# A change to a kernel

A Trainium2 kernel in Tile. Each change is traced through the code before it is run; then its result is given, and at the end why.

## The reference

~~~python
import numpy as np
import jax
import jax.numpy as jnp
def _softmax(x, axis=-1):
    return jax.nn.softmax(x, axis=axis)
def _gelu(x):
    return jax.nn.gelu(x, approximate=True)
def _silu(x):
    return jax.nn.silu(x)
def _sigmoid(x):
    return jax.nn.sigmoid(x)
def _layernorm(x, axis=-1, eps=1e-05):
    m = jnp.mean(x, axis=axis, keepdims=True)
    v = jnp.var(x, axis=axis, keepdims=True)
    return (x - m) / jnp.sqrt(v + eps)
def _scatter_add(tgt, idx, src, axis=0):
    return tgt.at[idx].add(src)
def _segment_sum(src, seg, n):
    return jax.ops.segment_sum(src, seg, n)
kernel_name = 'mk_gnn_preln_d1_gnn_r8_ce48a6'
def setup_inputs(seed: int=0):
    np.random.seed(seed)
    _w = jnp.asarray
    def _rec_inputs():
        import jax
        import jax.numpy as jnp
        _gk = jax.random.key(seed)
        x = -0.000202 + 1 * jax.random.normal(jax.random.fold_in(_gk, 1), (12500, 128), jnp.float32)
        src = jax.random.randint(jax.random.fold_in(_gk, 2), (400000,), 0, 12500, jnp.int32)
        dst = jax.random.randint(jax.random.fold_in(_gk, 3), (400000,), 0, 12500, jnp.int32)
        _o = jnp.argsort(dst, stable=True)
        src = src[_o]
        dst = dst[_o]
        edge_attr_32 = 0.000196303 + 1.00016 * jax.random.normal(jax.random.fold_in(_gk, 11), (400000, 32), jnp.float32)
        return (x, src, dst, edge_attr_32)
    x, src, dst, edge_attr_32 = _rec_inputs()
    def _L0_gnn_setup():
        import jax, jax.numpy as jnp
        import numpy as np
        N, E = (6250, 100000)
        ND, ED, OD = (128, 32, 128)
        key = jax.random.key(seed)
        ks = jax.random.split(key, 12)
        inp = {'x': jax.random.normal(ks[0], (N, ND), dtype=jnp.float32), 'ei': jax.random.randint(ks[1], (2, E), 0, N, dtype=jnp.int64), 'ea': jax.random.normal(ks[2], (E, ED), dtype=jnp.float32), 'w1': jax.random.normal(ks[3], (2 * ND + ED, OD), dtype=jnp.float32) / np.sqrt(2 * ND + ED), 'b1': jnp.zeros((OD,), dtype=jnp.float32), 'w2': jax.random.normal(ks[4], (OD, OD), dtype=jnp.float32) / np.sqrt(OD), 'b2': jnp.zeros((OD,), dtype=jnp.float32), 'w_ih': jax.random.normal(ks[5], (OD, 3 * ND), dtype=jnp.float32) / np.sqrt(OD), 'b_ih': jnp.zeros((3 * ND,), dtype=jnp.float32), 'w_hh': jax.random.normal(ks[6], (ND, 3 * ND), dtype=jnp.float32) / np.sqrt(ND), 'b_hh': jnp.zeros((3 * ND,), dtype=jnp.float32)}
        return inp
    _L0_gnn_all = _L0_gnn_setup()
    _L0_gnn_in = {k: v for k, v in _L0_gnn_all.items() if k in ('w1', 'b1', 'w2', 'b2', 'w_ih', 'b_ih', 'w_hh', 'b_hh')}
    del _L0_gnn_all
    return {'x': x, 'src': src, 'dst': dst, 'edge_attr_32': edge_attr_32, 'L0_gnn_w1': _L0_gnn_in['w1'], 'L0_gnn_b1': _L0_gnn_in['b1'], 'L0_gnn_w2': _L0_gnn_in['w2'], 'L0_gnn_b2': _L0_gnn_in['b2'], 'L0_gnn_w_ih': _L0_gnn_in['w_ih'], 'L0_gnn_b_ih': _L0_gnn_in['b_ih'], 'L0_gnn_w_hh': _L0_gnn_in['w_hh'], 'L0_gnn_b_hh': _L0_gnn_in['b_hh']}
def reference(x, src, dst, edge_attr_32, L0_gnn_w1, L0_gnn_b1, L0_gnn_w2, L0_gnn_b2, L0_gnn_w_ih, L0_gnn_b_ih, L0_gnn_w_hh, L0_gnn_b_hh):
    import jax
    import jax.numpy as jnp
    def _L0_gnn_ref(x, ei, ea, w1, b1, w2, b2, w_ih, b_ih, w_hh, b_hh):
        import jax, jax.numpy as jnp
        import numpy as np
        N, E = (6250, 100000)
        ND, ED, OD = (128, 32, 128)
        s, d = (ei[0], ei[1])
        h = jnp.concatenate([x[s], x[d], ea], axis=-1)
        m = jax.nn.relu(h @ w1 + b1) @ w2 + b2
        agg = jax.ops.segment_sum(m, d, num_segments=x.shape[0])
        gi = agg @ w_ih + b_ih
        gh = x @ w_hh + b_hh
        i_r, i_z, i_n = jnp.split(gi, 3, axis=-1)
        h_r, h_z, h_n = jnp.split(gh, 3, axis=-1)
        r = jax.nn.sigmoid(i_r + h_r)
        z = jax.nn.sigmoid(i_z + h_z)
        n = jnp.tanh(i_n + r * h_n)
        return (1.0 - z) * n + z * x
    edge_index = jnp.stack([src, dst])
    h = jnp.maximum(_layernorm(x, axis=-1), 0.0)
    x = x + _L0_gnn_ref(h, edge_index, edge_attr_32, L0_gnn_w1, L0_gnn_b1, L0_gnn_w2, L0_gnn_b2, L0_gnn_w_ih, L0_gnn_b_ih, L0_gnn_w_hh, L0_gnn_b_hh)
    return x
_drawn_inputs = setup_inputs
def setup_inputs(seed=0):
    import zlib
    import numpy as np
    out = dict(_drawn_inputs(seed))
    spreads = {'L0_gnn_b1': (0.0, 0.1),
     'L0_gnn_b2': (0.0, 0.1),
     'L0_gnn_b_ih': (0.0, 0.766),
     'L0_gnn_b_hh': (0.0, 0.8)}
    factors = {}
    for name, (base, spread) in spreads.items():
        noise = np.random.default_rng([zlib.crc32(name.encode()), seed]).standard_normal(out[name].shape)
        drawn = base * np.exp(spread * noise) if base else spread * noise
        out[name] = jnp.asarray(drawn.astype(out[name].dtype))
    for name, factor in factors.items():
        out[name] = (out[name] * factor).astype(out[name].dtype)
    return out
~~~

## The kernel

This version passes the check below.

~~~python
from contextlib import ExitStack
import concourse.bass as bass
import concourse.tile as tile
from concourse import mybir
from concourse._compat import with_exitstack
from concourse.masks import make_identity
F32 = mybir.dt.float32
F16 = mybir.dt.float16
I32 = mybir.dt.int32
U8 = mybir.dt.uint8
BF16 = mybir.dt.bfloat16
ET = mybir.EngineType
AF = mybir.ActivationFunctionType
ALU = mybir.AluOpType
AX = mybir.AxisListType
N, E, D, DE = 12500, 400000, 128, 32
T = E // 128
SUP = 20
GRP = 4
GPS = SUP // GRP
SUP0 = T % SUP
NS = T // SUP + 1
W = 128 - DE
V = 36
LAST = N - W
NT = -(-N // 128)
NFULL = N // 128
BAT = (4,) + (8,) * 11 + (NFULL - 92, 1)
RAW = 20
GBUFS = 19
EARLY = 11
PLACE = 8
LOAD = 32
STEP = {"act": 4, "dve": 4, "sp": 2}
SPREAD = {"act": 30, "dve": 46, "sp": 12}
NR = 12672
H_AT = 16512
SCALE = 16.0
ROW = 512
FREE, HOLD = -1, -2
@with_exitstack
def tile_gnn(ctx: ExitStack, tc: tile.TileContext, x, src, srcT, dstT, eaT, w1, b1, w2T, b2,
             wih, bih, whh, bhh, out):
    nc = tc.nc
    ctx.enter_context(tc.manual_schedule())
    const = ctx.enter_context(tc.tile_pool(name="const", bufs=1))
    hT_all = const.tile([128, N], F32, name="hT_all")
    h_bytes = hT_all.bitcast(U8)
    gp = ctx.enter_context(tc.tile_pool(name="gp", bufs=GBUFS))
    p2 = ctx.enter_context(tc.tile_pool(name="p2", bufs=2))
    p4 = ctx.enter_context(tc.tile_pool(name="p4", bufs=8))
    p3i = ctx.enter_context(tc.tile_pool(name="p3i", bufs=3))
    early = ExitStack()
    ge = early.enter_context(tc.tile_pool(name="ge", bufs=EARLY, side="right"))
    ps2 = ctx.enter_context(tc.tile_pool(name="ps2", bufs=2, space=bass.MemoryType.PSUM))
    ps1 = ctx.enter_context(tc.tile_pool(name="ps1", bufs=1, space=bass.MemoryType.PSUM))
    dram = ctx.enter_context(tc.tile_pool(name="dram", bufs=1, space=bass.MemoryType.DRAM))
    groups = []
    def tiles(k):
        return (0 if k == 0 else SUP0 + (k - 1) * SUP, SUP0 + k * SUP)
    for k in range(NS):
        t, end = tiles(k)
        while t < end:
            n = min(GRP, end - t)
            groups.append((k, t, n))
            t += n
    NG = len(groups)
    first = {}
    last = {}
    for g, (k, t, n) in enumerate(groups):
        first.setdefault(k, g)
        last[k] = g
    JOBS0 = 2 * EARLY + GBUFS
    BEGIN = {"act": JOBS0, "dve": JOBS0, "sp": JOBS0}
    mode, order = {}, {}
    for m, n in SPREAD.items():
        order[m] = []
    for m, n in SPREAD.items():
        lo = BEGIN[m] + 30
        for i in range(n):
            g = lo + int((i + 0.5) * (NG - 4 - lo) / n)
            while g in mode:
                g += 1
            mode[g] = m
            order[m].append(g)
    CH = PLACE * SUP
    src_i = {}
    def indices(c):
        if c * CH < T:
            n = min(CH, T - c * CH)
            src_i[c] = p3i.tile([128, CH], I32, name="src_i")
            nc.sync.dma_start(src_i[c][:, :n], srcT[:, c * CH:c * CH + n])
    indices(0)
    NPL = -(-NS // PLACE)
    dst_i = {}
    def dst_tile(c):
        if c >= NPL:
            return
        t0, t1 = tiles(c * PLACE)[0], tiles(min(NS, (c + 1) * PLACE) - 1)[1]
        dst_i[c] = p3i.tile([128, PLACE * SUP], I32, name="dst_i", bufs=2)
        nc.sync.dma_start(dst_i[c][:, :t1 - t0], dstT[:, t0:t1])
    ident = const.tile([128, 128], F32, name="ident")
    make_identity(nc, ident)
    ident_bf = const.tile([128, 128], BF16, name="ident_bf")
    nc.vector.tensor_copy(ident_bf, ident)
    unscale = const.tile([128, 128], F16, name="unscale")
    nc.vector.tensor_scalar(unscale, ident, 1.0 / SCALE, None, op0=ALU.mult)
    iota = const.tile([128, V], F16, name="iota")
    nc.gpsimd.iota(iota, pattern=[[1, V]], base=0, channel_multiplier=0,
                   allow_small_or_imprecise_dtypes=True)
    A = dram.tile([N, 2 * D], F16, name="A")
    stats = [dram.tile([NT * 128, 1], F32, name=f"stats{i}") for i in range(2)]
    S = dram.tile([NR, D + 1], F32, name="S")
    G = {}
    def early_group(g):
        return g < EARLY or EARLY + GBUFS <= g < 2 * EARLY + GBUFS
    taker, rings = {}, {True: [], False: []}
    for g in range(NG):
        if g not in mode:
            ring = rings[early_group(g)]
            size = EARLY if early_group(g) else GBUFS
            taker[g] = ring[-size] if len(ring) >= size else -1
            ring.append(g)
    def gather(g):
        if g >= NG:
            return
        if g in mode:
            return
        k, t0, n = groups[g]
        pool = ge if early_group(g) else gp
        G[g] = pool.tile([128, GRP, D], F32, name="G")
        table = x if g < RAW else A
        rows = G[g] if g < RAW else G[g].bitcast(F16)
        for j in range(n):
            c, i = divmod(t0 + j, CH)
            nc.gpsimd.indirect_dma_start(
                out=rows[:, j, :], out_offset=None, in_=table,
                in_offset=bass.IndirectOffsetOnAxis(ap=src_i[c][:, i:i + 1], axis=0))
    for g in range(RAW):
        gather(g)
    def sub(k, j):
        shift = max(0, tiles(k)[0] * 128 * N // E - LAST)
        return min(max(j * GRP * 128 * N // E - 8 + shift, 0), W - V)
    offs = const.tile([128, 2, SUP], F32, name="offs")
    OHB = [[const.tile([128, GRP, W], F32, name=f"OH{j}_{i}") for i in range(2)]
           for j in range(GPS)]
    for j in range(GPS):
        for i, k in enumerate((1, NS - 1)):
            nc.vector.memset(offs[:, i, j * GRP:(j + 1) * GRP], float(sub(k, j)))
            nc.vector.memset(OHB[j][i], 0.0)
    w1a = const.tile([128, D], F32, name="w1a")
    nc.scalar.dma_start(w1a, w1[0:128, :])
    eps = const.tile([128, 1], F32, name="eps")
    nc.vector.memset(eps, 1e-5)
    ones = const.tile([1, 128], F32, name="ones")
    nc.vector.memset(ones, 1.0)
    brow = const.tile([33, 512], F32, name="brow")
    nc.vector.memset(brow, 0.0)
    TOT = [const.tile([128, 2 * W], F32, name=f"TOT{i}") for i in range(2)]
    DEG = [const.tile([33, 2 * W], F32, name=f"DEG{i}") for i in range(2)]
    for i in range(2):
        nc.vector.memset(TOT[i], 0.0)
        nc.vector.memset(DEG[i], 0.0)
        nc.vector.memset(DEG[i][32:33, :W], 1.0)
    def bn(pool, xs, P, n):
        b = pool.tile([128, SUP, 6], F32, name="bn")
        mv = pool.tile([128, SUP, 2], F32, name="mv")
        for j in range(n):
            nc.vector.bn_stats(b[:P, j, :], xs(j))
        for j in range(n):
            nc.vector.bn_aggr(mv[:P, j, :], b[:P, j, :])
        return mv
    def bn_sqrt(pool, mv, P, n):
        s = pool.tile([128, SUP], F32, name="s")
        nc.scalar.activation(s[:P, :n], mv[:P, :n, 1], AF.Sqrt, bias=eps[:P, :])
        return mv, s
    def bn_fin(pool, st, mvs, P, n):
        mv, s = mvs
        y = pool.tile([128, SUP], F32, name="y")
        nc.vector.reciprocal(y[:P, :n], s[:P, :n])
        v = pool.tile([128, SUP], F32, name="v")
        nc.vector.tensor_scalar(v[:P, :n], mv[:P, :n, 1], 1e-5, -0.5, op0=ALU.add, op1=ALU.mult)
        nc.vector.tensor_tensor(v[:P, :n], v[:P, :n], y[:P, :n], op=ALU.mult)
        nc.vector.tensor_tensor(v[:P, :n], v[:P, :n], y[:P, :n], op=ALU.mult)
        nc.vector.scalar_tensor_tensor(st[:P, :n, 0], v[:P, :n], 1.5, y[:P, :n],
                                       op0=ALU.add, op1=ALU.mult)
        nc.vector.scalar_tensor_tensor(st[:P, :n, 1], mv[:P, :n, 0], -1.0, st[:P, :n, 0],
                                       op0=ALU.mult, op1=ALU.mult)
    def relu_norm(o, xi, st):
        nc.scalar.activation(o, xi, AF.Relu, bias=st[:, 1:2], scale=st[:, 0:1])
    st_all = const.tile([128, NT, 2], F32, name="st_all")
    nc.vector.memset(st_all[:, NFULL, :], 0.0)
    with tc.tile_pool(name="pp", bufs=3) as pp:
        bats = [(sum(BAT[:b]), n) for b, n in enumerate(BAT)]
        xs = {}
        def PB(b):
            return 128 if bats[b][0] < NFULL else N - NFULL * 128
        def nodes(t, i0, n, P):
            return t[i0 * 128:i0 * 128 + n * P, :].rearrange("(i p) f -> p i f", p=P)
        def load(b):
            if b < len(bats):
                i0, n = bats[b]
                P = PB(b)
                xs[b] = pp.tile([128, 8, D], F32, name="xs", bufs=5)
                nc.sync.dma_start(xs[b][:P, :n, :], nodes(x, i0, n, P))
        mvs, asb = {}, {}
        def stat(b):
            if b < len(bats):
                i0, n = bats[b]
                mvs[b] = bn(pp, lambda j: xs[b][:PB(b), j, :], PB(b), n)
        def sqr(b):
            if b < len(bats):
                mvs[b] = bn_sqrt(pp, mvs[b], PB(b), bats[b][1])
        def fin(b):
            if b < len(bats):
                i0, n = bats[b]
                bn_fin(pp, st_all[:, i0:i0 + n, :], mvs.pop(b), PB(b), n)
        for b in range(5):
            load(b)
        w1b = const.tile([128, D], F32, name="w1b")
        nc.sync.dma_start(w1b, w1[128:256, :])
        wih_s = const.tile([128, 3 * D], F32, name="wih_s")
        nc.sync.dma_start(wih_s, wih)
        whh_s = const.tile([128, 3 * D], F32, name="whh_s")
        nc.sync.dma_start(whh_s, whh)
        w2T_s = const.tile([128, D], F32, name="w2T_s")
        nc.sync.dma_start(w2T_s, w2T)
        b2_s = const.tile([128, 1], F32, name="b2_s")
        nc.sync.dma_start(b2_s, b2.rearrange("(f o) -> f o", o=1))
        rows = const.tile([1, 6 * D + D], F32, name="rows")
        nc.sync.dma_start(rows[:, 0:384], bih.rearrange("(o f) -> o f", o=1))
        nc.sync.dma_start(rows[:, 384:768], bhh.rearrange("(o f) -> o f", o=1))
        nc.sync.dma_start(rows[:, 768:896], b1.rearrange("(o f) -> o f", o=1))
        RW = []
        for i in range(3):
            r = const.tile([128, D], F32, name=f"RW{i}")
            nc.sync.dma_start(r[W:128, :], w1[256:288, :])
            RW.append(r)
        indices(1)
        base_d = const.tile([1, NS - 1], I32, name="base_d")
        nc.sync.dma_start(base_d, dstT[0:1, SUP0::SUP])
        dst_tile(0)
        stat(0)
        sqr(0)
        fin(0)
        stat(1)
        sqr(1)
        chunks = [(b, c) for b, (i0, n) in enumerate(bats) for c in range(0, n, 4)]
        def chunk(q):
            b, c = chunks[q]
            i0, n = bats[b]
            return b, i0, c, min(n, c + 4), PB(b), (i0 + c) * 128
        pts, pas = {}, {}
        NC = len(chunks)
        for q in range(NC + 3):
            if q < NC:
                b, i0, c, e, P, n0 = chunk(q)
                if c == 0:
                    stat(b + 2)
                    fin(b + 1)
            if 1 <= q <= NC:
                b, i0, c, e, P, n0 = chunk(q - 1)
                pts[q - 1] = ps2.tile([128, 512], F32, name="oh")
                for j in range(c, e):
                    nc.tensor.transpose(pts[q - 1][:, (j - c) * P:(j - c + 1) * P],
                                        xs[b][:P, j, :], ident[:P, :P])
                if e == bats[b][1]:
                    load(b + 5)
            if q >= 3:
                b, i0, c, e, P, n0 = chunk(q - 3)
                if c == 0:
                    asb[b] = pp.tile([128, 8, 2 * D], F16, name="asb", bufs=2)
                hi, lo = asb[b][:P, c:e, :D], asb[b][:P, c:e, D:]
                pa = pas.pop(q - 3)[:P, :e - c, :]
                nc.scalar.activation(hi, pa, AF.Copy, scale=SCALE)
            if q < NC:
                b, i0, c, e, P, n0 = chunk(q)
                for j in range(c, e):
                    relu_norm(xs[b][:P, j, :], xs[b][:P, j, :], st_all[:P, i0 + j, :])
                if e == bats[b][1]:
                    sqr(b + 2)
            if 1 <= q <= NC:
                b, i0, c, e, P, n0 = chunk(q - 1)
                copy = nc.scalar.copy if q % 4 == 0 else nc.vector.tensor_copy
                copy(hT_all[:, n0:n0 + (e - c) * P], pts.pop(q - 1)[:, :(e - c) * P])
            if q >= 3:
                b, i0, c, e, P, n0 = chunk(q - 3)
                nc.vector.scalar_tensor_tensor(lo, pa, SCALE, hi, op0=ALU.mult,
                                               op1=ALU.subtract)
                if e == bats[b][1]:
                    nc.sync.dma_start(nodes(A, i0, e, P), asb[b][:P, :e, :])
            if 2 <= q <= NC + 1:
                b, i0, c, e, P, n0 = chunk(q - 2)
                pas[q - 2] = ps2.tile([128, GRP, D], F32, name="pre")
                for j in range(c, e):
                    nc.tensor.matmul(pas[q - 2][:P, j - c, :],
                                     hT_all[:, n0 + (j - c) * P:n0 + (j - c + 1) * P], w1a,
                                     start=True, stop=True)
        pt = ps2.tile([128, 512], F32, name="oh")
        stT = pp.tile([NT, 2, 128], F32, name="stT", bufs=1)
        for i in range(2):
            nc.tensor.transpose(pt[:NT, i * 128:(i + 1) * 128], st_all[:, :, i], ident)
        nc.vector.tensor_copy(stT.rearrange("i c p -> i (c p)"), pt[:NT, :256])
        for i in range(2):
            nc.sync.dma_start(stats[i].rearrange("(i p) o -> i (p o)", p=128), stT[:, i, :])
    p3 = ctx.enter_context(tc.tile_pool(name="p3", bufs=3, reuse_waits="tile"))
    base_f = const.tile([1, NS], F32, name="base_f")
    nc.vector.tensor_copy(base_f[:, 1:], base_d)
    nc.vector.memset(base_f[:, 0:1], 0.0)
    nc.vector.tensor_scalar(base_f, base_f, float(LAST), 0.0, op0=ALU.min, op1=ALU.max)
    base_i = const.tile([1, NS], I32, name="base_i")
    nc.vector.tensor_copy(base_i, base_f)
    base_b = const.tile([128, NS], F32, name="base_b")
    pm = ps1.tile([128, 512], F32, name="misc")
    nc.tensor.matmul(pm[:, :NS], ones, base_f, start=True, stop=True)
    nc.vector.tensor_copy(base_b, pm[:, :NS])
    dloc = const.tile([128, T], F16, name="dloc")
    lim = const.tile([128, 2, NPL], F32, name="lim")
    def place(c):
        if c >= NPL:
            return
        k0, k1 = c * PLACE, min(NS, (c + 1) * PLACE)
        t0, t1 = tiles(k0)[0], tiles(k1 - 1)[1]
        df = p2.tile([128, PLACE * SUP], F32, name="dst_f")
        nc.vector.tensor_copy(df[:, :t1 - t0], dst_i.pop(c)[:, :t1 - t0])
        if k0 == 0:
            nc.vector.tensor_copy(dloc[:, :SUP0], df[:, :SUP0])
        kb = max(k0, 1)
        tb = tiles(kb)[0]
        nc.vector.tensor_tensor(
            dloc[:, tb:t1].rearrange("p (k t) -> p k t", t=SUP),
            df[:, tb - t0:t1 - t0].rearrange("p (k t) -> p k t", t=SUP),
            base_b[:, kb:k1, None].to_broadcast([128, k1 - kb, SUP]), op=ALU.subtract)
        if k0 == 0:
            nc.vector.tensor_tensor(dloc[:, :SUP0], dloc[:, :SUP0], offs[:, 0, :SUP0],
                                    op=ALU.subtract)
        ke = min(k1, NS - 1)
        te = tb + (ke - kb) * SUP
        v = dloc[:, tb:te].rearrange("p (k t) -> p k t", t=SUP)
        nc.vector.tensor_tensor(v, v, offs[:, 0:1, :].to_broadcast([128, ke - kb, SUP]),
                                op=ALU.subtract)
        if ke < k1:
            nc.vector.tensor_tensor(dloc[:, te:t1], dloc[:, te:t1], offs[:, 1, :],
                                    op=ALU.subtract)
        nc.vector.tensor_reduce(lim[:, 0, c:c + 1], dloc[:, t0:t1], AX.X, ALU.max)
        nc.vector.tensor_reduce(lim[:, 1, c:c + 1], dloc[:, t0:t1], AX.X, ALU.min)
    place(0)
    dst_tile(1)
    b1b = const.tile([128, D], F32, name="b1b")
    pm = ps1.tile([128, 512], F32, name="nd")
    nc.tensor.matmul(pm[:, :D], ones, rows[:, 768:896], start=True, stop=True)
    nc.vector.tensor_copy(b1b, pm[:, :D])
    w2ih = const.tile([128, 3 * D], F32, name="w2ih")
    delta_r = const.tile([1, NS - 1], F32, name="delta_r")
    delta_c = const.tile([1, NS - 1], F32, name="delta_c")
    delta_i = const.tile([1, NS - 1], I32, name="delta_i")
    def node_setup():
        nc.vector.tensor_tensor(delta_r, base_f[:, 1:], base_f[:, :-1], op=ALU.subtract)
        nc.vector.tensor_scalar(delta_c, delta_r, float(W), 0.0, op0=ALU.min, op1=ALU.max)
        nc.vector.tensor_copy(delta_i, delta_c)
        pm = ps1.tile([128, 512], F32, name="nd")
        nc.tensor.matmul(pm[:, :384], w2T_s, wih_s, start=True, stop=True)
        nc.vector.tensor_copy(w2ih, pm[:, :384])
        pm = ps1.tile([128, 512], F32, name="misc")
        nc.tensor.matmul(pm[0:1, :384], b2_s, wih_s, start=True, stop=True)
        nc.vector.tensor_copy(brow[0:1, :384], pm[0:1, :384])
        nc.vector.tensor_tensor(rows[:, 0:256], rows[:, 0:256], rows[:, 384:640], op=ALU.add)
        nc.vector.tensor_copy(brow[32:33, 0:384], rows[:, 0:384])
        nc.vector.tensor_copy(brow[32:33, 384:512], rows[:, 640:768])
    flag = const.tile([1, 1], I32, name="flag")
    def check_windows():
        m = const.tile([128, 2], F32, name="lim1")
        nc.vector.tensor_reduce(m[:, 0:1], lim[:, 0, :], AX.X, ALU.max)
        nc.vector.tensor_reduce(m[:, 1:2], lim[:, 1, :], AX.X, ALU.min)
        bad = const.tile([128, 2], F32, name="bad")
        nc.vector.tensor_scalar(bad[:, 0:1], m[:, 0:1], float(V - 1), None, op0=ALU.is_gt)
        nc.vector.tensor_scalar(bad[:, 1:2], m[:, 1:2], 0.0, None, op0=ALU.is_lt)
        one = const.tile([128, 1], F32, name="one")
        nc.vector.tensor_tensor(one, bad[:, 0:1], bad[:, 1:2], op=ALU.max)
        pm = ps1.tile([128, 512], F32, name="misc")
        nc.tensor.transpose(pm[0:1, :128], one, ident)
        f = const.tile([1, 4], F32, name="flags")
        nc.vector.tensor_reduce(f[:, 0:1], pm[0:1, :128], AX.X, ALU.max)
        nc.vector.tensor_tensor(delta_r, delta_r, delta_c, op=ALU.not_equal)
        nc.vector.tensor_reduce(f[:, 1:2], delta_r, AX.X, ALU.max)
        nc.vector.tensor_scalar(f[:, 2:3], base_f[:, NS - 1:NS], float(LAST), None,
                                op0=ALU.not_equal)
        nc.vector.tensor_reduce(f[:, 3:4], f[:, 0:3], AX.X, ALU.max)
        nc.vector.tensor_copy(flag, f[:, 3:4])
    Ls, xw, hT, regs, dcol, OH, RT, HE, SEG = ({} for _ in range(9))
    def fetch(k):
        if k >= NS:
            return
        t0, t1 = tiles(k)
        Ls[k] = p3.tile([128, SUP * 128], F32, name="L", bufs=2)
        nc.sync.dma_start(Ls[k][W:128, :(t1 - t0) * 128], eaT[:, t0 * 128:t1 * 128])
    def fetch_window(k):
        if k >= NS:
            return
        b = nc.sync.value_load(base_i[0:1, k:k + 1], min_val=0, max_val=LAST)
        regs[k] = b
        xw[k] = p4.tile([W, D], F32, name="xw")
        nc.sync.dma_start(xw[k], x[bass.ds(b, W), :])
        dcol[k] = p4.tile([W, GPS], F32, name="dcol")
    def window(k):
        if k >= NS:
            return
        b = nc.scalar.value_load(base_i[0:1, k:k + 1], min_val=0, max_val=LAST)
        hT[k] = p4.tile([128, W], F32, name="hT")
        nc.scalar.copy(hT[k], hT_all[:, bass.ds(b, W)])
        yield
        pm = ps1.tile([128, 512], F32, name="misc")
        nc.tensor.matmul(pm[:W, :D], hT[k], w1b, start=True, stop=True)
        yield
        nc.vector.tensor_tensor(RW[k % 3][:W, :], pm[:W, :D], b1b[:W, :], op=ALU.add)
    def onehot(g):
        if g >= NG:
            return
        k, t0, n = groups[g]
        j = g - first[k]
        o = sub(k, j)
        if o != sub(1, j):
            nc.vector.memset(OHB[j][k % 2], 0.0)
        OH[g] = OHB[j][k % 2]
        nc.vector.tensor_tensor(
            OH[g][:, :n, o:o + V], dloc[:, t0:t0 + n, None].to_broadcast([128, n, V]),
            iota[:, None, :].to_broadcast([128, n, V]), op=ALU.is_equal)
    def raw_h(g):
        if g < RAW:
            for j in range(groups[g][2]):
                relu_norm(G[g][:, j, :], G[g][:, j, :], HE[g][:, j, :])
    def raw_stats(g):
        if g < RAW:
            n = groups[g][2]
            HE[g] = bn_sqrt(p2, bn(p2, lambda j: G[g][:, j, :], 128, n), 128, n)
    def raw_fin(g):
        if g < RAW:
            n = groups[g][2]
            st = p2.tile([128, GRP, 2], F32, name="st_raw", bufs=4)
            bn_fin(p2, st[:, :n, :], HE[g], 128, n)
            HE[g] = st
    PT, PP = {}, {}
    def flip(g):
        if g >= NG:
            return
        k, t0, n = groups[g]
        PT[g] = ps2.tile([128, 512], F32, name="oh")
        for j in range(n):
            nc.tensor.transpose(PT[g].bitcast(BF16)[:W, j * 128:(j + 1) * 128],
                                OH[g].bitcast(BF16)[:, j, 1::2], ident_bf)
    def unflip(g):
        if g >= NG:
            return
        k, t0, n = groups[g]
        c0 = (t0 - tiles(k)[0]) * 128
        nc.scalar.activation(Ls[k][:W, c0:c0 + n * 128], PT.pop(g).bitcast(BF16)[:W, :n * 128], AF.Copy,
                             accum_out=dcol[k][:, g - first[k]:g - first[k] + 1])
        if g < RAW:
            pt = ps1.tile([128, 512], F32, name="misc")
            for j in range(n):
                nc.tensor.transpose(pt[:, j * 128:(j + 1) * 128], G[g][:, j, :], ident)
            hT = p3.tile([128, 512], F32, name="hTe", bufs=2)
            nc.vector.tensor_copy(hT[:, :n * 128], pt[:, :n * 128])
            HE[g] = hT
    def pre(g):
        if g >= NG:
            return
        k, t0, n = groups[g]
        c0 = (t0 - tiles(k)[0]) * 128
        PP[g] = ps2.tile([128, GRP, D], F32, name="pre")
        rows = g not in HE
        if rows:
            parts = G.pop(g).bitcast(F16)
            for i in range(2):
                nc.tensor.matmul(PP[g][:, :n, :], unscale, parts[:, :n, i * D:(i + 1) * D],
                                 start=i == 0, stop=False)
        for j in range(n):
            nc.tensor.matmul(PP[g][:, j, :], Ls[k][:, c0 + j * 128:c0 + (j + 1) * 128],
                             RW[k % 3], start=not rows, stop=rows and j == n - 1)
            if not rows:
                nc.tensor.matmul(PP[g][:, j, :], HE[g][:, j * 128:(j + 1) * 128], w1a,
                                 start=False, stop=True)
    def relu(g):
        if g >= NG:
            return
        n = groups[g][2]
        RT[g] = p3.tile([128, GRP, D], F32, name="R", bufs=3)
        nc.scalar.activation(RT[g][:, :n, :], PP.pop(g)[:, :n, :], AF.Relu)
        G.pop(g, None)
        HE.pop(g, None)
    def seg(g):
        k, t0, n = groups[g]
        if g == first[k]:
            SEG[k] = ps2.tile([128, 512], F32, name="seg")
        for j in range(n):
            o = 0 if g == first[k] and j == 0 else sub(k, g - first[k])
            e = W if g == first[k] and j == 0 else o + V
            nc.tensor.matmul(SEG[k][:, o:e], RT[g][:, j, :], OH[g][:, j, o:e],
                             start=(g == first[k] and j == 0), stop=(g == last[k] and j == n - 1))
        RT.pop(g)
        OH.pop(g)
    def carry(k, pm):
        cur, prv = TOT[k % 2], TOT[(k + 1) % 2]
        dcur, dprv = DEG[k % 2], DEG[(k + 1) % 2]
        if k == 0:
            nc.vector.tensor_copy(cur[:, :W], SEG[k][:, :W])
            nc.vector.tensor_copy(dcur[0:1, :W], pm[0:1, :W])
        else:
            d = nc.vector.value_load(delta_i[0:1, k - 1:k], min_val=0, max_val=W)
            nc.vector.tensor_tensor(cur[:, :W], SEG[k][:, :W], prv[:, bass.ds(d, W)], op=ALU.add)
            nc.vector.tensor_tensor(dcur[0:1, :W], pm[0:1, :W], dprv[0:1, bass.ds(d, W)],
                                    op=ALU.add)
    def gates_mm(pn, S, dg, hT):
        nc.tensor.matmul(pn[:W, :], dg, brow, start=True, stop=False)
        yield
        nc.tensor.matmul(pn[:W, 0:256], hT, whh_s[:, 0:256], start=False, stop=False)
        nc.tensor.matmul(pn[:W, 384:512], hT, whh_s[:, 256:384], start=False, stop=False)
        yield
        nc.tensor.matmul(pn[:W, 0:384], S, w2ih, start=False, stop=True)
    def gates(pn, xi, hT=None, h=None):
        rz = p2.tile([W, 256], F32, name="rz")
        nc.scalar.activation(rz, pn[:W, 0:256], AF.Sigmoid)
        yield 3
        t = p2.tile([W, D], F32, name="t")
        nc.vector.tensor_tensor(t, rz[:, 0:128], pn[:W, 384:512], op=ALU.mult)
        yield 1
        nc.vector.tensor_tensor(t, t, pn[:W, 256:384], op=ALU.add)
        yield 2
        if h is None:
            h = pn[:W, 256:384]
            nc.tensor.transpose(h, hT, ident)
        nn = p2.tile([W, D], F32, name="nn")
        nc.scalar.activation(nn, t, AF.Tanh)
        yield 2
        d = p2.tile([W, D], F32, name="d")
        nc.vector.tensor_tensor(d, h, nn, op=ALU.subtract)
        yield FREE
        o = p2.tile([W, D], F32, name="o")
        nc.vector.tensor_tensor(o, xi, nn, op=ALU.add)
        yield 1
        nc.vector.tensor_tensor(d, d, rz[:, 128:256], op=ALU.mult)
        yield 1
        nc.vector.tensor_tensor(o, o, d, op=ALU.add)
        yield o
    def node(k):
        ng = last[k] - first[k] + 1
        ds1 = p2.tile([W, 1], F32, name="ds1")
        nc.vector.tensor_reduce(ds1, dcol[k][:, :ng], AX.X, ALU.add)
        yield 1
        pn = ps1.tile([128, 512], F32, name="nd")
        nc.tensor.matmul(pn[0:1, :W], ds1, ident[:W, :W], start=True, stop=True)
        yield 2
        carry(k, pn)
        yield 2
        yield HOLD
        pn = ps1.tile([128, 512], F32, name="nd")
        for _ in gates_mm(pn, TOT[k % 2][:, :W], DEG[k % 2][:, :W], hT[k]):
            yield 1
        yield 2
        for o in gates(pn, xw[k], hT=hT[k]):
            yield o if isinstance(o, int) else 0
        yield 8
        nc.sync.dma_start(out[bass.ds(regs[k], W), :], o)
    pj = []
    late = ExitStack()
    by_hand = [g for m in ("sp", "act", "dve") for g in order[m]]
    NJ = len(by_hand)
    NSP = len(order["sp"])
    place_of = const.tile([NJ, 2], F32, name="place_of")
    for i, (to_sp, to_others) in enumerate(((ROW, 4), (0, H_AT))):
        nc.vector.memset(place_of[:, i:i + 1], float(to_others))
        nc.vector.memset(place_of[:NSP, i:i + 1], float(to_sp))
    A_bytes = A.bitcast(U8).rearrange("n f -> (n f)")
    at = const.tile([NJ, GRP * 128], I32, name="at")
    def job_indices(r):
        t0 = groups[by_hand[r]][1]
        nc.sync.dma_start(at[r:r + 1, :], src[t0 * 128:(t0 + GRP) * 128].rearrange(
            "(o e) -> o e", o=1))
    def one_by_one(m, g):
        k, t0, n = groups[g]
        et = {"act": ET.Activation, "dve": ET.DVE, "sp": ET.SP}[m]
        r = by_hand.index(g)
        if m == "sp":
            G[g] = pj[0].tile([128, GRP, D], F32, name="G_sp")
            rows = G[g].bitcast(U8)
        else:
            HE[g] = pj[0].tile([128, GRP * 128], F32, name=f"HE_{m}")
            he = HE[g].bitcast(U8)
        for e0 in range(0, n * 128, LOAD):
            low, high = (0, ROW * (N - 1)) if m == "sp" else (H_AT, H_AT + 4 * (N - 1))
            _, vals = nc.values_load_multi_w_load_instructions(
                at[r:r + 1, e0:e0 + LOAD], engines=[et], min_val=low, max_val=high,
                skip_runtime_bounds_check_because="src holds numbers of nodes")
            for i, v in enumerate(vals):
                e = e0 + i
                if m == "act":
                    nc.scalar.copy(he[:, e * 4:e * 4 + 4], h_bytes[:, bass.ds(v - H_AT, 4)])
                elif m == "dve":
                    nc.vector.tensor_reduce(he[:, e * 4:e * 4 + 4],
                                            h_bytes[:, bass.ds(v - H_AT, 4), None],
                                            AX.X, ALU.max)
                else:
                    nc.sync.dma_start(rows[e % 128:e % 128 + 1, e // 128, :],
                                      A_bytes[bass.ds(v, ROW)].rearrange("(o f) -> o f", o=1))
                if i % STEP[m] == STEP[m] - 1:
                    yield
    jobs = {}
    for m, gl in order.items():
        start = BEGIN[m]
        for g in gl:
            end = g - (8 if m == "sp" else 4)
            jobs.setdefault(start, []).append((m, g, end - start))
            start = end
    live = {}
    PH = 4
    def run_jobs(g, phase):
        if g == JOBS0 and phase == 0:
            early.close()
            pj.append(late.enter_context(tc.tile_pool(name="pj", bufs=2, side="right")))
        if phase == 0:
            for m, q, span in jobs.get(g, ()):
                steps = groups[q][2] * 128 // STEP[m]
                live[m] = [one_by_one(m, q), g, span, steps, 0]
        for m, job in list(live.items()):
            it, start, span, steps, done = job
            want = -(-steps * ((g - start) * PH + phase + 1) // (span * PH))
            while job[4] < want:
                job[4] += 1
                if next(it, "end") == "end":
                    del live[m]
                    break
    asked = [RAW]
    def gathers(g):
        while asked[0] < NG and (asked[0] in mode or taker[asked[0]] < g + 2):
            gather(asked[0])
            asked[0] += 1
    def run(it):
        for _ in it:
            pass
    gathers(0)
    fetch_window(0)
    fetch(0)
    fetch_window(1)
    fetch(1)
    fetch_window(2)
    run(window(0))
    run(window(1))
    for g in range(6):
        if g < 5:
            onehot(g)
        raw_stats(g)
        if g >= 1:
            raw_fin(g - 1)
            raw_h(g - 1)
        if 4 <= g:
            pre(g - 4)
        if 1 <= g < 5:
            flip(g - 1)
        if 2 <= g < 5:
            unflip(g - 2)
    relu(0)
    nodes_left = []
    windows_left = []
    def step_nodes(g):
        late_by = len(nodes_left) - 2
        ahead = 0
        for q in list(nodes_left):
            it, wait, free = q
            if wait == HOLD:
                wait = HOLD if g < RAW - 6 or ahead else 0
            elif wait > 1 and late_by <= 0:
                wait -= 1
            else:
                wait = next(it, None)
                if wait is None:
                    nodes_left.remove(q)
                elif wait == FREE:
                    q[2], wait = True, 0
            q[1] = wait
            if not q[2]:
                ahead += 1
                if wait != HOLD or ahead == 2:
                    break
    for g in range(NG):
        k, t0, n = groups[g]
        j = g - first[k]
        gathers(g)
        if j == 0:
            if k == 1:
                fetch(2)
            fetch_window(k + 3)
            if k:
                windows_left.append(window(k + 1))
                nodes_left.append([node(k - 1), 0, False])
        if j == 3:
            fetch(k + 2)
        if j == 0 and k % PLACE == 1:
            indices(k // PLACE + 2)
        if j == 0 and k % PLACE == 3:
            place(k // PLACE + 1)
            dst_tile(k // PLACE + 2)
        if g == NG - 40:
            check_windows()
        for r in range(3 * g, min(3 * g + 3, NJ)):
            job_indices(r)
        if g == JOBS0 - 2:
            nc.vector.tensor_scalar(at, at, place_of[:, 0:1], place_of[:, 1:2],
                                    op0=ALU.mult, op1=ALU.add)
        def step(left):
            if next(left[0], "end") == "end":
                left.pop(0)
        def other(phase):
            run_jobs(g, phase)
            if windows_left and phase % 2 == 0:
                step(windows_left)
            for _ in range(max(1, 2 * len(nodes_left) - 3)):
                step_nodes(g)
        other(0)
        raw_fin(g + 5)
        raw_stats(g + 6)
        onehot(g + 5)
        flip(g + 4)
        raw_h(g + 5)
        other(1)
        unflip(g + 3)
        pre(g + 2)
        other(2)
        relu(g + 1)
        seg(g)
        if g == 0:
            node_setup()
        other(3)
    nodes_left.append([node(NS - 1), 0, False])
    for it, _, _ in nodes_left:
        run(it)
    late.close()
    fb = ctx.enter_context(tc.tile_pool(name="fb", bufs=1, side="right"))
    def general_setup():
        z = fb.tile([128, 11 * (D + 1)], F32, name="z")
        nc.vector.memset(z, 0.0)
        Sv = S.rearrange("(p r) f -> p (r f)", p=128)
        for i in range(9):
            nc.sync.dma_start(Sv[:, i * 11 * (D + 1):(i + 1) * 11 * (D + 1)], z)
        low = fb.tile([128, 128], F32, name="low")
        nc.gpsimd.iota(low, pattern=[[-1, 128]], base=0, channel_multiplier=1,
                       allow_small_or_imprecise_dtypes=True)
        nc.vector.tensor_scalar(low, low, 0.0, None, op0=ALU.is_gt)
        spare = fb.tile([128, 1], F32, name="spare")
        nc.gpsimd.iota(spare, pattern=[[1, 1]], base=N, channel_multiplier=1,
                       allow_small_or_imprecise_dtypes=True)
        return low, spare
    def rows_of(o, table, idx):
        nc.gpsimd.indirect_dma_start(
            out=o, out_offset=None, in_=table,
            in_offset=bass.IndirectOffsetOnAxis(ap=idx[:, 0:1], axis=0))
    def general_edges(i, low, spare):
        isrc = fb.tile([128, 1], I32, name="isrc")
        nc.sync.dma_start(isrc, srcT[:, bass.ds(i, 1)])
        idst = fb.tile([128, 1], I32, name="idst")
        nc.sync.dma_start(idst, dstT[:, bass.ds(i, 1)])
        ea = fb.tile([128, 128], F32, name="ea")
        nc.sync.dma_start(ea[W:128, :], eaT[:, bass.ds(i * 128, 128)])
        parts = fb.tile([128, 2 * D], F16, name="parts")
        rows_of(parts, A, isrc)
        xd = fb.tile([128, D], F32, name="xd")
        rows_of(xd, x, idst)
        sd = [fb.tile([128, 1], F32, name=f"sd{i}") for i in range(2)]
        for i in range(2):
            rows_of(sd[i], stats[i], idst)
        nc.scalar.activation(xd, xd, AF.Relu, bias=sd[1], scale=sd[0])
        pm = ps1.tile([128, 512], F32, name="misc")
        nc.tensor.transpose(pm[:, :D], xd, ident)
        hT = fb.tile([128, D], F32, name="hT")
        nc.vector.tensor_copy(hT, pm[:, :D])
        pn = ps1.tile([128, 512], F32, name="nd")
        nc.tensor.matmul(pn[:, :D], hT, w1b, start=True, stop=False)
        nc.tensor.matmul(pn[:, :D], ea[W:128, :], RW[0][W:128, :], start=False, stop=True)
        R = fb.tile([128, D + 1], F32, name="R1")
        ag = fb.tile([128, D], F32, name="ag")
        nc.vector.tensor_tensor(ag, parts[:, :D], parts[:, D:], op=ALU.add)
        nc.vector.scalar_tensor_tensor(ag, ag, 1.0 / SCALE, b1b, op0=ALU.mult, op1=ALU.add)
        nc.vector.tensor_tensor(ag, ag, pn[:, :D], op=ALU.add)
        nc.scalar.activation(R[:, :D], ag, AF.Relu)
        nc.vector.memset(R[:, D:D + 1], 1.0)
        df = fb.tile([128, 1], F32, name="df")
        nc.vector.tensor_copy(df, idst)
        dw = fb.tile([128, 128], F32, name="dw")
        nc.vector.tensor_copy(dw, df.to_broadcast([128, 128]))
        pm = ps1.tile([128, 512], F32, name="misc")
        nc.tensor.transpose(pm[:, :128], dw, ident)
        M = fb.tile([128, 128], F32, name="M")
        nc.vector.tensor_tensor(M, pm[:, :128], dw, op=ALU.is_equal)
        pn = ps1.tile([128, 512], F32, name="nd")
        nc.tensor.matmul(pn[:, :D + 1], M, R, start=True, stop=True)
        nc.vector.tensor_tensor(M, M, low, op=ALU.mult)
        cnt = fb.tile([128, 1], F32, name="cnt")
        nc.vector.tensor_reduce(cnt, M, AX.X, ALU.max)
        mv = fb.tile([128, 1], F32, name="mv1")
        nc.vector.tensor_tensor(mv, spare, df, op=ALU.subtract)
        nc.vector.tensor_tensor(mv, mv, cnt, op=ALU.mult)
        nc.vector.tensor_tensor(mv, mv, df, op=ALU.add)
        ito = fb.tile([128, 1], I32, name="ito")
        nc.vector.tensor_copy(ito, mv)
        sg = fb.tile([128, D + 1], F32, name="sg")
        rows_of(sg, S, idst)
        nc.vector.tensor_tensor(sg, sg, pn[:, :D + 1], op=ALU.add)
        nc.gpsimd.indirect_dma_start(
            out=S, out_offset=bass.IndirectOffsetOnAxis(ap=ito[:, 0:1], axis=0),
            in_=sg, in_offset=None)
    def general_nodes(sl):
        xn = fb.tile([W, D], F32, name="xn")
        nc.sync.dma_start(xn, x[sl, :])
        sn = fb.tile([W, 2], F32, name="sn")
        for i in range(2):
            nc.sync.dma_start(sn[:, i:i + 1], stats[i][sl, :])
        Sn = fb.tile([W, D + 1], F32, name="Sn")
        nc.sync.dma_start(Sn, S[sl, :])
        h = fb.tile([W, D], F32, name="hn")
        relu_norm(h, xn, sn)
        pm = ps1.tile([128, 512], F32, name="misc")
        nc.tensor.transpose(pm[:, 0:W], h, ident[:W, :W])
        nc.tensor.transpose(pm[:, 128:128 + W], Sn[:, :D], ident[:W, :W])
        nc.tensor.transpose(pm[0:1, 256:256 + W], Sn[:, D:D + 1], ident[:W, :W])
        hT = fb.tile([128, W], F32, name="hnT")
        nc.vector.tensor_copy(hT, pm[:, 0:W])
        ST = fb.tile([128, W], F32, name="SnT")
        nc.vector.tensor_copy(ST, pm[:, 128:128 + W])
        nc.vector.tensor_copy(DEG[0][0:1, :W], pm[0:1, 256:256 + W])
        pn = ps1.tile([128, 512], F32, name="nd")
        for _ in gates_mm(pn, ST, DEG[0][:, :W], hT):
            pass
        for o in gates(pn, xn, h=h):
            pass
        nc.sync.dma_start(out[sl, :], o)
    f = nc.values_load(flag[0:1, 0:1], min_val=0, max_val=1)
    with tc.If(f == 1):
        consts = general_setup()
        with tc.For_i(0, T, 1) as i:
            general_edges(i, *consts)
        with tc.For_i(0, N // W, 1) as i:
            general_nodes(bass.ds(i * W, W))
        general_nodes(slice(LAST, N))
_OUTS = [((12500, 128), 'float32')]
def kernel(**inputs):
    import numpy as _np
    import concourse.bacc as _bacc
    import concourse.tile as _tile
    from concourse import mybir as _mybir
    from concourse.bass_utils import run_bass_kernel_spmd as _run
    a = {k: _np.asarray(v) for k, v in inputs.items()}
    ins = {
        "x": a["x"],
        "src": a["src"],
        "srcT": a["src"].reshape(T, 128).T,
        "dstT": a["dst"].reshape(T, 128).T,
        "eaT": a["edge_attr_32"].T,
        "w1": a["L0_gnn_w1"],
        "b1": a["L0_gnn_b1"],
        "w2T": a["L0_gnn_w2"].T,
        "b2": a["L0_gnn_b2"],
        "wih": a["L0_gnn_w_ih"],
        "bih": a["L0_gnn_b_ih"],
        "whh": a["L0_gnn_w_hh"],
        "bhh": a["L0_gnn_b_hh"],
    }
    nc = _bacc.Bacc("TRN2", target_bir_lowering=False, num_devices=1)
    arrays, args = {}, []
    for name, v in ins.items():
        v = _np.ascontiguousarray(v)
        arrays[f"in_{name}"] = v
        args.append(nc.dram_tensor(f"in_{name}", v.shape, _mybir.dt.from_np(v.dtype),
                                   kind="ExternalInput").ap())
    for i, (shape, dtype) in enumerate(_OUTS):
        dt = _mybir.dt.from_np(_np.dtype(dtype))
        args.append(nc.dram_tensor(f"out_{i}", shape, dt, kind="ExternalOutput").ap())
    with _tile.TileContext(nc) as tc:
        tile_gnn(tc, *args)
    r = _run(nc, [arrays], core_ids=[0])
    return r.results[0]["out_0"]
~~~

## The check

Each version is built for the chip and then run in the instruction-level simulator with its race detector on. The run must end, and the outputs must be finite and agree with the reference within bounds. A version can fail by a data race, a semaphore race, a deadlock, NaN or inf, wrong values, a read of memory that it has not written, or a refusal by the build. The simulator fills memory that was never written with NaN and refuses most reads of bytes that still belong to an earlier tile. Tile gives a tile its slot at its first write; tiles of one tag take their slots in the order in which the code first writes them, while other ready work may be reordered; a deadlock over slots is found when the kernel is built.

## Change 1, to the kernel above

~~~diff
--- before.py
+++ after.py
@@ -570,6 +570,9 @@
     for i, (to_sp, to_others) in enumerate(((ROW, 4), (0, H_AT))):
         nc.vector.memset(place_of[:, i:i + 1], float(to_others))
         nc.vector.memset(place_of[:NSP, i:i + 1], float(to_sp))
+    first_of_two = const.tile([128, 2], I32, name="first_of_two")
+    nc.vector.memset(first_of_two[:, 0:1], -1)
+    nc.vector.memset(first_of_two[:, 1:2], 0)
     A_bytes = A.bitcast(U8).rearrange("n f -> (n f)")
     at = const.tile([NJ, GRP * 128], I32, name="at")
     def job_indices(r):
@@ -596,14 +599,19 @@
                 if m == "act":
                     nc.scalar.copy(he[:, e * 4:e * 4 + 4], h_bytes[:, bass.ds(v - H_AT, 4)])
                 elif m == "dve":
-                    nc.vector.tensor_reduce(he[:, e * 4:e * 4 + 4],
-                                            h_bytes[:, bass.ds(v - H_AT, 4), None],
-                                            AX.X, ALU.max)
+                    if i % 2:
+                        a, b = (h_bytes[:, bass.ds(u - H_AT, 4)].bitcast(I32)
+                                for u in (vals[i - 1], v))
+                        nc.vector.tensor_scalar(HE[g].bitcast(I32)[:, e - 1:e + 1], first_of_two,
+                                                a, b, op0=ALU.bitwise_and, op1=ALU.bitwise_xor)
                 else:
                     nc.sync.dma_start(rows[e % 128:e % 128 + 1, e // 128, :],
                                       A_bytes[bass.ds(v, ROW)].rearrange("(o f) -> o f", o=1))
                 if i % STEP[m] == STEP[m] - 1:
                     yield
+        if m == "dve":
+            two = HE[g].bitcast(I32).rearrange("p (e two) -> p e two", two=2)
+            nc.vector.tensor_tensor(two[:, :, 0], two[:, :, 0], two[:, :, 1], op=ALU.bitwise_xor)
     jobs = {}
     for m, gl in order.items():
         start = BEGIN[m]
~~~

### Trace

1. The diff, hunk by hunk.
 - Hunk 1 adds `first_of_two`, a `const` tile [128, 2] I32 (8 bytes of data per partition), with column 0 set to -1 and column 1 to 0 by VectorE.
 - Hunk 2, first part: in `one_by_one` for `m == "dve"`, one `tensor_reduce` per edge becomes one `tensor_scalar` per two edges. It reads `first_of_two` and two register-addressed [128, 1] scalars of `hT_all`, and writes I32 columns e-1 and e of `HE[g]`.
 - Hunk 2, second part: after both loops, a `tensor_tensor` xor over all even and odd columns of `HE[g]`, placed behind the last `yield`.
 - No PSUM bank, pool tag or hand-written semaphore changes.

2. The new tile. `first_of_two` gets both columns from its two memsets, in the `const` pool with bufs=1, before any job runs. The first reader is a dve job from g = JOBS0 = 2*11+19 = 41. Nothing rewrites it. Every column is therefore written before its first read, under that name.

3. Arithmetic of the new instruction. Column 0: (-1 & a) ^ b = a ^ b. Column 1: (0 & a) ^ b = b. So after each pair, column e-1 holds a ^ b and column e holds b. The Trainium skill (DVE: scalar operands, raw-bit mode) states that in bit-vector mode a 4-byte pointer scalar arrives as raw bits, and that two pointer scalars must share a dtype; both are I32 here. Column e-1 is an intermediate: it becomes a only after the tail `two[:, :, 0] ^= two[:, :, 1]`.

4. Indices. LOAD = 32 is even, so `vals[i - 1]` always belongs to the same load. First pair: e0=0, i=1, e=1, columns 0:2. Middle: e0=256, i=17, e=273, columns 272:274. Last: e0=480, i=31, e=511, columns 510:512. Each even i issues nothing, and all 512 columns are covered. For a node number q the register holds 4q+H_AT, so `v - H_AT` = 4q, a multiple of 4, as an I32 operand needs.

5. Can the builder take `h_bytes[:, bass.ds(u - H_AT, 4)].bitcast(I32)` as a pointer scalar? The operand is 4 bytes in SBUF, one I32 per partition, starting at partition 0 like the other input. How a bitcast of a register-offset slice is lowered is not in the printed lines; nothing printed speaks against it, so no refusal is claimed.

6. Does the tail run? It stands after the final `if i % STEP[m] == STEP[m] - 1: yield`. For dve, STEP is 4, so a group of four tiles yields 512/4 = 128 times. The 128th `next` stops at the last yield, right after edge 511; only a 129th `next` would execute the xor. The question is who calls it.

7. The schedule by hand. T = 3125, SUP0 = 5, NS = 157, so NG = 2 + 156*5 = 782. lo = 41+30 = 71. First dve group: 71 + int(0.5*707/46) = 71+7 = 78. Second: 71 + int(1.5*707/46) = 71+23 = 94. The act groups near them are 82 and 106, so there is no collision. In `jobs`, job 0 has start 41, end 78-4 = 74, span 33. Then `start = end`, so job 1 is filed under 74, with end 90 and span 16.

8. Calls for job 0. `steps` = 128. At g=73, phase 3: want = ceil(128*((73-41)*4+4)/(33*4)) = ceil(128*132/132) = 128. The job has then had exactly 128 calls and is suspended at its last yield, still in `live["dve"]`.
 At g=74, phase 0, `run_jobs` first runs `for m, q, span in jobs.get(g, ())`, and `live[m] = [one_by_one(m, q), g, span, steps, 0]` overwrites the entry with job 1. The loop over `live.items()` comes after that. The old generator is dropped at its yield and its tail never executes. The want of 129 that would have reached it is never computed for job 0.

9. A middle trip and the last. Job 1 (start 74, span 16): at g=89, phase 3, want = 128*64/64 = 128; at g=90 job 2 replaces it. Every later dve job begins at its predecessor's end, so the same holds for jobs 0 to 44. The 46th has no successor: at its end, phase 0, want = 129, the tail runs and `"end"` deletes it. So 45 of 46 dve groups keep a ^ b in their even columns. In the older code nothing followed the last yield, so dropping the generator lost no instruction.

10. What those columns hold. `hT_all` is relu(layernorm(x)), so sign bits are clear. For a in [1,2) the biased exponent is 127, and for b in [2,4) it is 128; 127 ^ 128 = 255, all ones. With unequal mantissas that is NaN, with equal ones inf. For roughly normal data the fractions are about 0.136 and 0.023, so about 0.6 percent of pairs hit this. One group has 256 pairs on 128 partitions, 32768 words, giving about 200 such words.

11. Where they go. `pre(78)` at g=76 feeds `HE[g][:, j*128:(j+1)*128]` to the matmul with `w1a`; a NaN in one column spoils all 128 features of that edge in `PP`. `relu` passes it to `RT`, if a NaN survives the activation. `seg` multiplies `RT` by `OH`, and 0*NaN is NaN, so the whole slice o:o+V of the window becomes NaN. `carry` moves overlapping sums into later windows, and `node` writes the result of `gates` to `out`. Were NaN turned to zero by Relu, finite wrong messages would remain, since half the columns are xors of two nodes.

12. Remaining places. The fallback `general_nodes` does not repair this: `check_windows` tests destinations only. The xor operands of the tail are SBUF and I32, in place at equal stride, legal where it does run. Writes to `HE[g]` and the later matmul reads go through the same tile, which Tile orders.

13. Weighing. The lost tail is certain on every schedule, because it is settled by Python at build time in `run_jobs`. Its first visible effect is non-finite words from exponents 127 and 128 xored, reaching the matmuls and the output. Merely wrong finite values is the second possibility, and a refusal over the register-addressed scalars is a smaller one. Forecast: the version fails with NaN.

Verdict before the run: it produces NaN or inf (chance of passing: 3 in 100).

### Result

The version produced NaN or inf.

~~~text
NonfiniteError: HE_dve_4153 has 47 nan elements, 0.286865234375%
~~~

## Trying a fix

Step 8 found it: `run_jobs` replaces the generator before its tail xor. `HE_dve_4153` is a dve `HE[g]`; 47 words at 0.286865234375 percent means 16384 read, one 128 by 128 slice in `pre`, near step 10's rate. The xor must precede the last yield.

~~~diff
--- before.py
+++ after.py
@@ -608,9 +608,10 @@
                     nc.sync.dma_start(rows[e % 128:e % 128 + 1, e // 128, :],
                                       A_bytes[bass.ds(v, ROW)].rearrange("(o f) -> o f", o=1))
+                if m == "dve" and e == n * 128 - 1:
+                    two = HE[g].bitcast(I32).rearrange("p (e two) -> p e two", two=2)
+                    nc.vector.tensor_tensor(two[:, :, 0], two[:, :, 0], two[:, :, 1],
+                                            op=ALU.bitwise_xor)
                 if i % STEP[m] == STEP[m] - 1:
                     yield
-        if m == "dve":
-            two = HE[g].bitcast(I32).rearrange("p (e two) -> p e two", two=2)
-            nc.vector.tensor_tensor(two[:, :, 0], two[:, :, 0], two[:, :, 1], op=ALU.bitwise_xor)
     jobs = {}
     for m, gl in order.items():
~~~

The 128th `next` of each dve job, reached at phase 3 of the group before its end, now issues the xor after column 511 is written and before the yield. For group 78 that is g=73, ahead of `pre(78)` at g=76. All 46 groups have n = 4, so every column is covered once. The remaining risk is a wrong raw-bit value that the NaN hid; the NaN rate matches the exact xor, so a pass is likely. Chance of passing: 92 in 100.

The patched version passed the check.

The pass confirms that the xor, issued by the 128th call before the last `yield`, gives values within the bounds. The patch cures the fault, adds no order beyond what the in-place xor needs, and keeps the whole change. Of the printed jobs, `act` and `sp` issue nothing behind their last `yield`, so no other place needs mending. The try's "phase 3" is false for job 0: with span 33, `want` is already ceil(128*131/132) = 128 at g=73, phase 2, so its 128th `next` comes there. For the later jobs, whose spans are much shorter, phase 3 holds. The patched version was not run on a chip.

## Why change 1 failed

The deciding rule comes from the code: a statement behind a generator's last `yield` needs one more `next` than there are yields. `run_jobs` gives that call only to a job that is still in `live` at its end, and a successor filed under the same g takes the entry first.

A chip would be harmed too (not run): the instruction is absent from the program, so wrong bits reach the matmul. In the passing kernel nothing followed the last `yield`, so dropping the generator lost nothing.

The trace in hindsight. Steps 6 to 8 decided it; step 10 gave the NaN arithmetic. Step 9 has one false number: "at its end, phase 0, want = 129". The last dve group is 770 and its predecessor 754, so the span is 16 and `want` is ceil(128*65/64) = 130; the 129th `next` still ends the generator, so the conclusion stands. The first result settles step 5's doubt: the program built and ran with the bitcast scalars. Step 11's path through `relu`, `seg` and `out` stays untested, because the check stopped on an `HE_dve` tile; its clause "if a NaN survives the activation" stays open. The pass of the patched version bears out step 3's arithmetic for both columns.

To carry over. When work is added after the last `yield` of a generator that a scheduler steps, count the scheduler's calls against the yields, and check whether the generator is dropped or replaced before the extra call that would run the tail.
